# A change to a kernel

A Trainium2 kernel in raw Bass. Each change is traced through the code before it is run; then its result is given, and at the end why.

## The inputs

From the reference program:

~~~python
kernel_name = 'mk_seq_postln_d1_jaxref_r8_7f67aa'
~~~

The reference program's inputs, by name, type and shape:

~~~text
L0_attn_X: float32 [1, 1024, 256]
L0_attn_W_in: float32 [768, 256]
L0_attn_b_in: float32 [768]
L0_attn_W_out: float32 [256, 256]
L0_attn_b_out: float32 [256]
L0_ffn_gate_w: float32 [256, 8]
L0_ffn_fc1_w: float32 [8, 256, 256]
L0_ffn_fc1_b: float32 [8, 256]
L0_ffn_fc2_w: float32 [8, 256, 256]
L0_ffn_fc2_b: float32 [8, 256]
L0_ffn_alpha: float32 [8]
~~~

## The kernel

This version passes the check below. Parts that the changes do not touch are left out, as marked.

~~~python
from contextlib import ExitStack
import numpy as np
import concourse.bass as bass
from concourse import mybir
ALU = mybir.AluOpType
PE, DVE, SP = mybir.EngineType.PE, mybir.EngineType.DVE, mybir.EngineType.SP
BF16 = mybir.dt.bfloat16
I32 = mybir.dt.int32
ACT = mybir.ActivationFunctionType
AX_X = mybir.AxisListType.X
F32 = mybir.dt.float32
F32R = mybir.dt.float32r
P = 128
ROPE_THETA = 10000.0
LN_EPS = 1e-5
NORM_FLOOR = 1e-12
SLOT_TILES = 14
STEPS = 21
W1_SLOTS = 4
ROUTED = 7
DENSE_BEHIND = 3
HELD = SLOT_TILES - 1
GATHERED_FIRST = 5
W2_AFTER_GATHER = {5: (2, 0), 6: (2, 1), 9: (3, 0), 10: (3, 1)}
OUT_LOW = 32
GATE_COLS = 10
X_HIGH, X_LOW = 64, 96
HOT_GROUPS = ((0, 8), (8, 14))
MASKED = -3.0e38
WARM_LOADS = 11
def layer_kernel(nc, x_tok, x_t, w_kv_t, w_q_t, w_out_t, w_out_n, b_rows, b_out, rope_tok, rope_t,
                 columns, tables, expert_w, fc2_b, out, x1_rows, pair_rows):
    _, T, D = x_tok.shape
    S = T * P
    KD = D // P
    E = expert_w.shape[0]
    ROT = 2 * rope_tok.shape[-1]
    HALF = rope_tok.shape[-1]
    NH = S // 512
    TPH = T // NH
    TS = SLOT_TILES
    RT = ROUTED
    FIRST_ROUTED = T - RT
    assert (D, KD, NH, E, T) == (256, 2, 2, 8, 8)
    with ExitStack() as ctx:
        def sb(name, shape, dt=F32):
            return ctx.enter_context(nc.sbuf_tensor(name, shape, dt))
        def sem(name):
            return ctx.enter_context(nc.semaphore(name))
        ps = ctx.enter_context(nc.psum_tensor("ps", [P, 8, 512], F32))
# ... lines 51 to 54 left out
        G = GATE_COLS
# ... lines 56 to 58 left out
        out_stat = sb("out_stat", [P, S], F32R)
# ... lines 60 to 76 left out
        at = [0]
        def table(n):
            at[0] += n
            return tab[:, at[0] - n:at[0]]
# ... lines 81 to 89 left out
        qo_parts = sb("qo_parts", [P, 2 * KD * D + 2 * KD * (D + G)], F32R)
        def weight_part(at, cols):
            return qo_parts[:, at:at + KD * cols].rearrange("p (k d) -> p k d", k=KD)
        wq_hi, wq_lo = weight_part(0, D), weight_part(KD * D, D)
# ... lines 94 to 104 left out
        gT_lo = sb("gT_lo", [P, KD, S], F32R)
# ... lines 106 to 125 left out
        which = sb("which", [P, 2, T])
# ... lines 127 to 161 left out
        held_row = sb("held_row", [P, 1])
# ... lines 163 to 172 left out
        w_step = sb("w_step", [P, STEPS])
        y_plus = sb("y_plus", [P, 2, D])
        x0T = sb("x0T", [P, KD, P])
        g0 = sb("g0", [P, 2, KD, P])
        g = bkv[:].rearrange("p (n k c) -> p n k c", n=2, k=KD)
        w_out_n_sb = y_plus[:]
        w1_now = rT[:].rearrange("p a (b k d) -> p (a b) k d", b=W1_SLOTS // 2, k=KD)
        w2_hi = [part[:].rearrange("p k s -> p (k s)") for part in (fT_hi, fT_lo)]
        w2_lo = [wkv_parts[:].rearrange("p h k d -> p (h k d)"), qo_parts[:, 0:E * D]]
        g_hi, g_lo = (out_stat[:, 2 * D * h:2 * D * (h + 1)].rearrange("p (n c) -> p n c", n=2) for h in range(2))
        xs = early
        token_row = qT[:, 0:RT * P]
        held_hot = wkv[:].rearrange("p k d -> p (k d)")[:, 0:RT * P]
        y_acc = kv[:].rearrange("p t d -> p (t d)")
        def g_flat(half_no):
            return (gT_hi, gT_lo)[half_no][:].bitcast(F32).rearrange("p k s -> p (k s)")
        def xg(i):
            return g_flat(i // 8)[:, (i % 8) * D:(i % 8 + 1) * D]
        def pair(t, k):
            return g_flat(t // 4)[:, (t % 4) * 2 * D + k * D:(t % 4) * 2 * D + (k + 1) * D]
# ... lines 193 to 201 left out
        weight_hi_ok, weight_lo_ok, xT_hi_ok, xT_lo_ok = (
            sem(n) for n in "weight_hi_ok weight_lo_ok xT_hi_ok xT_lo_ok".split())
        WQ_PARTS, WO_PARTS, W2_PARTS = KD, KD + 1, 2 * KD + 1
# ... lines 205 to 208 left out
        a_mm, acol_ok = (sem(n) for n in "a_mm acol_ok".split())
        o_mm, ones_ok, bo_ok, x_gate_lo_ok, z_ok, stats_ok, mv_ok, sd_ok, rstd_ok, shift_ok, x1_ok, x1_pool_ok, sq_ok, x0T_mm, gate_sum_mm, gate_w_ok, x_gate_mm, x_gate_hi_ok, w_gate_mm, w_gate_ok, pad_ok = (
            sem(n) for n in "o_mm ones_ok bo_ok x_gate_lo_ok z_ok stats_ok mv_ok sd_ok rstd_ok shift_ok x1_ok x1_pool_ok sq_ok x0T_mm gate_sum_mm gate_w_ok x_gate_mm x_gate_hi_ok w_gate_mm w_gate_ok pad_ok".split())
        ident0, ident_ok, const_ok, all_ones_ok, earlier_ok = (
            sem(n) for n in "ident0 ident_ok const_ok all_ones_ok earlier_ok".split())
        route, gap_ok, th_ok, wt_ok, alp_sel_ok, alp_of_ok, chosen_ok, base_ok, pos_mm, keys_ok, tile_id_ok, hot_ok, inv_mm, idx_ok, scatter_ok, w_parts_ok, step_w_ok, w_mm, first_ok, w_off_ok, y_off_ok, w_side, b_off_ok, w_step_ok, e_no_ok, passed_ok = (
            sem(n) for n in "route gap_ok th_ok wt_ok alp_sel_ok alp_of_ok chosen_ok base_ok pos_mm keys_ok tile_id_ok hot_ok inv_mm idx_ok scatter_ok w_parts_ok step_w_ok w_mm first_ok w_off_ok y_off_ok w_side b_off_ok w_step_ok e_no_ok passed_ok".split())
        xs_mm, xs_ok, fc1_mm, g_ok, fc2_mm, acc0_ok, y_read, y_ok = (
            sem(n) for n in "xs_mm xs_ok fc1_mm g_ok fc2_mm acc0_ok y_read y_ok".split())
        w2_lo_pool_ok, g_hi_ok, g_lo_ok = (sem(n) for n in "w2_lo_pool_ok g_hi_ok g_lo_ok".split())
        w1_in = [sem(f"w1_in{i}") for i in range(W1_SLOTS)]
        x0T_ok, comb0_ok, comb0T_mm, comb0T_ok, d_fc1_mm, d_g_ok, d_fc2_mm, d_add_ok, token_row_ok, held_row_ok, held_hot_ok, zeros_ok, l_zero, sum2_ok = (
            sem(n) for n in "x0T_ok comb0_ok comb0T_mm comb0T_ok d_fc1_mm d_g_ok d_fc2_mm d_add_ok token_row_ok held_row_ok held_hot_ok zeros_ok l_zero sum2_ok".split())
        stats2_ok, mv2_ok, sd2_ok, rstd2_ok, shift2_ok, out_ok, out_pool_ok, out_dve_ok = (
            sem(n) for n in "stats2_ok mv2_ok sd2_ok rstd2_ok shift2_ok out_ok out_pool_ok out_dve_ok".split())
        def raw(part):
            return part.bitcast(F32)
        def half(n):
            return slice(n * 512, (n + 1) * 512)
        def tile(t):
            return slice(t * P, (t + 1) * P)
        POOL_ROTATES = ((0, 2), (2, 4), (4, 6), (6, 8))
        def pairs(ap):
            return ap.rearrange("p t (c i) -> p t c i", c=2)
        def rotary_product(t0, t1, part, c):
            tiles = slice(t0, t1)
            return (pairs((rot_a, rot_b)[part][:, tiles, :])[:, :, c, :],
                    pairs(kv[:, tiles, 0:ROT])[:, :, c if part == 0 else 1 - c, :], rtok[:, part, tiles, :])
        def rotary_sum(t0, t1, c):
            tiles = slice(t0, t1)
            return (pairs(kv[:, tiles, 0:ROT])[:, :, c, :], pairs(rot_a[:, tiles, :])[:, :, c, :],
                    pairs(rot_b[:, tiles, :])[:, :, c, :])
        EVEN, ODD = slice(0, HALF), slice(HALF, ROT)
        Q_BANK = ((4, 5), (0, 1))
        X0T_BANK = 2
        GATE_W_BANK, X_GATE_BANK = 6, (3, 2)
        SUM_AT, W_GATE_AT, B_GATE_AT = 0, 32, 64
        POS_BANK, INV_BANK = 4, 1
        COMB_BANK = 2
        INV_AT, W_AT = 128, 256
        W_BANK = INV_BANK
        def loaded(engine, row, most, reason, s0=0, s1=STEPS):
            _, values = nc.values_load_multi_w_load_instructions(row[0:1, s0:s1], engines=[engine], min_val=0, max_val=most,
                                                                 skip_runtime_bounds_check_because=reason)
            return list(values)
        XS_BANK, H_BANK, Y_BANK = (0, 2), (3, 6), (5, 7)
        DENSE_BANK = (5, 7, 0, 4, 5, 4, 7, 5, 7)
        POOL_PAIRS = (3, 6)
        PE_PAIRS = (1, 2, 4, 5, 7)
        ACT_TILES = ((0,), (1, 2), (4,), (5,))
        LAST_GROUPS = ((0,), (1, 2), (3, 4), (5, 6), (7,))
        HELD_BANK = (0, 1, 2, 4, 6, 3, 7)
        def summed(t):
            return acc[:, 0, :] if t == 0 else ps[:, HELD_BANK[t - FIRST_ROUTED], 0:D]
        def total(t):
            return z[:, t, :] if t in POOL_PAIRS else summed(t)
        DENSE_AHEAD = E - DENSE_BEHIND
        def dense_expert(n):
            return n if n < DENSE_AHEAD else E + DENSE_AHEAD - n
        DENSE_LAST = (E - 1, E - 2, E - 3)
        def two_experts(j):
            return slice(2 * j * D, (2 * j + 2) * D)
        def w2_of(j, k):
            return wres[:, KD + k, 2 * j:2 * j + 2, :].rearrange("p e d -> p (e d)")
        def w2_low_terms(j, k):
            return w2_lo[k][:, two_experts(j)], w2_of(j, k), raw(w2_hi[k][:, two_experts(j)])
        def load_pairs(queue, t):
            queue.dma_start(g_flat(t // 4)[:, (t % 4) * 2 * D:(t % 4 + 1) * 2 * D],
                            pair_rows.rearrange("(p t k) d -> p (t k d)", t=T, k=2)
                            [:, t * 2 * D:(t + 1) * 2 * D]).then_inc(l_pair[t - FIRST_ROUTED], 16)
        def dense_sum(n):
            return ps[:, DENSE_BANK[n], 0:D]
        def two(bank, i):
            return ps[:, bank[i % 2], 0:D]
        block = ctx.enter_context(nc.Block())
        @block.sync
        def _(sp):
            def load_x_t(c):
                part = slice(c * 256, (c + 1) * 256)
                sp.dma_start(xT[:, :, part], x_t[:, :, part]).then_inc(l_xT[c], 16)
# ... lines 289 to 332 left out
            for j, group in enumerate(LAST_GROUPS):
                if j < len(LAST_GROUPS) - 1:
                    sp.wait_ge(out_ok, ACT_TILES[j][-1] + 1 - sum(t < ACT_TILES[j][-1] for t in POOL_PAIRS))
                    if group[0] in POOL_PAIRS or group[-1] in POOL_PAIRS:
                        sp.wait_ge(out_pool_ok, sum(t <= group[-1] for t in POOL_PAIRS))
# ... lines 338 to 343 left out
        def _(pool):
# ... lines 345 to 387 left out
            g_.tensor_tensor(bo_parts[OUT_LOW:OUT_LOW + 1, 0:D], bo[OUT_LOW:OUT_LOW + 1, 0:D],
                            raw(bo_parts[OUT_LOW:OUT_LOW + 1, 0:D]), ALU.subtract).then_inc(bo_ok, 1)
            pool.wait_ge(bo_ok, 2)
            pool.wait_ge(l_rT, 16)
            pool.wait_ge(rot_ok, len(POOL_ROTATES))
            pool.wait_ge(weight_lo_ok, WO_PARTS + KD)
            pool.wait_ge(q_raw_ok, 1)
            g_.tensor_tensor(qb[EVEN, 1, :], qT[ODD, half(1)], rT[ODD, 1, half(1)], ALU.mult).then_inc(q_other_ok, 1)
# ... lines 396 to 399 left out
            g_.tensor_tensor(gT_lo[:, 0, half(1)], qT[:, half(1)], raw(gT_hi[:, 0, half(1)]),
                            ALU.subtract).then_inc(q_rot_lo1_ok, 1)
            def gather(i):
                g_.indirect_dma_start(out=xg(i), out_offset=None, in_=x1_rows[:, :],
                                      in_offset=bass.IndirectOffsetOnAxis(ap=gather_i[:, i:i + 1], axis=0))\
                  .then_inc(x_in[i], 16)
            def scatter(i):
                pool.wait_ge(y_ok, i + E)
                g_.indirect_dma_start(out=pair_rows[:, :],
                                      out_offset=bass.IndirectOffsetOnAxis(ap=scatter_i[:, i:i + 1], axis=0),
                                      in_=y_acc[:, i * D:(i + 1) * D], in_offset=None)\
                  .then_inc(scattered, 16)
            sides = [0]
            def w_side_of(ins):
                sides[0] += 1
                ins.then_inc(w_side, 1)
                pool.wait_ge(w_side, sides[0])
# ... lines 417 to 419 left out
            g_.iota(token_row.rearrange("p (t c) -> p t c", t=RT), pattern=[[1, RT], [T, P]], base=FIRST_ROUTED,
                    channel_multiplier=0, allow_small_or_imprecise_dtypes=True).then_inc(token_row_ok, 1)
            for j in range(T // 4, T // 2):
                pool.wait_ge(shift_ok, j + 1)
# ... lines 424 to 440 left out
            w_side_of(g_.tensor_copy(w_parts[:, 0, :], w_of[:]))
            w_side_of(g_.tensor_tensor(w_rest[:, 0, :], w_of[:], w_parts[:, 0, :], ALU.subtract))
            w_side_of(g_.tensor_copy(w_parts[:, 1, :], w_rest[:, 0, :]))
            w_side_of(g_.tensor_tensor(w_rest[:, 1, :], w_rest[:, 0, :], w_parts[:, 1, :], ALU.subtract))
            g_.tensor_copy(w_parts[:, 2, :], w_rest[:, 1, :]).then_inc(w_parts_ok, 1)
            pool.wait_ge(x1_stored, 16 * (T // 2))
            pool.wait_ge(idx_ok, 1)
            for i in range(TS):
                if i >= GATHERED_FIRST:
                    pool.wait_ge(xs_ok, i - GATHERED_FIRST + 1)
                gather(i)
                if i in W2_AFTER_GATHER:
                    j, k = W2_AFTER_GATHER[i]
                    pool.wait_ge(weight_hi_ok, W2_PARTS + 2 * j + k + 1)
                    g_.tensor_tensor(*w2_low_terms(j, k), ALU.subtract).then_inc(w2_lo_pool_ok, 1)
            pool.wait_ge(token_row_ok, 1)
            pool.wait_ge(held_row_ok, 1)
            for t in range(RT):
                g_.tensor_scalar(held_hot[:, tile(t)], token_row[:, tile(t)], held_row[:, 0:1], None,
                                 ALU.is_equal).then_inc(held_hot_ok, 1)
            pool.wait_ge(scatter_ok, 1)
            pool.wait_ge(l_zero, 16 * RT)
            for i in range(HELD):
                scatter(i)
            for t in POOL_PAIRS:
                pool.wait_ge(l_pair[t - FIRST_ROUTED], 16)
                g_.tensor_tensor(total(t), pair(t, 0), pair(t, 1), ALU.add).then_inc(pool_pair_ok, 1)
            for t in POOL_PAIRS:
                pool.wait_ge(shift2_ok, 3 if t in LAST_GROUPS[2] else 4)
# ... lines 470 to 472 left out
        def _(act):
            a = nc.scalar
            def x_high(c):
                part = slice(c * 256, (c + 1) * 256)
                act.wait_ge(l_xT[c], 16)
                a.copy(fT_hi[:, :, part], xT[:, :, part]).then_inc(xT_hi_ok, 1)
            for k in range(KD):
                act.wait_ge(l_wkv[k], 16)
                a.copy(wkv_hi[:, k, :], wkv[:, k, :]).then_inc(weight_hi_ok, 1)
                x_high(k)
            x_high(2)
            x_high(3)
            act.wait_ge(l_wq, 16)
            a.copy(wq_hi[:], wq[:]).then_inc(weight_hi_ok, 1)
            def k_square(t):
                act.wait_ge(kv_ok, t + 1)
                a.activation(gT_lo[:, t // TPH, (t % TPH) * D:(t % TPH + 1) * D], kv[:, t, 0:D], ACT.Square,
                             accum_out=ksq[:, t:t + 1]).then_inc(ksq_ok, 1)
            def k_norm(n):
                act.wait_ge(ksq_ok, (n + 1) * TPH)
                q4 = slice(n * TPH, (n + 1) * TPH)
                a.activation(knorm[:, q4], ksq[:, q4], ACT.Sqrt).then_inc(knorm_ok, 1)
            def v_scaled(t):
                act.wait_ge(krec_ok, t // TPH + 1)
                a.activation(z[:, t, :], kv[:, t, D:2 * D], ACT.Copy, scale=krec[:, t:t + 1]).then_inc(vs_ok, 1)
# ... lines 498 to 510 left out
            def q_raw():
                act.wait_ge(q_mm, 3)
                a.activation(qT[:, half(1)], ps[:, Q_BANK[1][0], :], ACT.Identity,
                             bias=bq[:, 0:1]).then_inc(q_raw_ok, 1)
            def q_pass(n):
                act.wait_ge(q_mm, 2 * n + 2)
                a.activation(gT_hi[:, 1, half(n)], ps[:, Q_BANK[n][1], :], ACT.Identity,
                             bias=bq[:, 1:2]).then_inc(q_hi_ok, 1)
            def q_rot_high(n):
                act.wait_ge((q_rot_ok, q_sum1_ok)[n], 1)
                a.copy(gT_hi[:, 0, half(n)], qT[:, half(n)]).then_inc(q_hi_ok, 1)
            for t in range(TPH, T):
                v_scaled(t)
# ... lines 524 to 527 left out
            for k in range(KD):
                act.wait_ge(acol_ok, k + 1)
                a.activation(wo_hi[:, k, :], wout[:, k, :], ACT.Copy, scale=acol[:, k:k + 1]).then_inc(weight_hi_ok, 1)
            def x_gate_high(n):
                act.wait_ge(x_gate_mm, n + 1)
                a.copy(out_stat[X_HIGH:X_HIGH + 2 * G, half(n)],
                       ps[X_HIGH:X_HIGH + 2 * G, X_GATE_BANK[n], :]).then_inc(x_gate_hi_ok, 1)
# ... lines 535 to 540 left out
            def root(j):
                act.wait_ge(mv_ok, 2 * j + 2)
                a.activation(sd[:, 2 * j:2 * j + 2], mv[:, 2 * j:2 * j + 2, 1], ACT.Sqrt,
                             bias=eps[:]).then_inc(sd_ok, 1)
            act.wait_ge(const_ok, 1)
            def normalise(j, src, dst, shifts, done):
                act.wait_ge(shifts, j + 1)
                for t in (2 * j, 2 * j + 1):
                    a.activation(dst[:, t, :], src[:, t, :], ACT.Identity, scale=rstd[:, t:t + 1],
                                 bias=shift[:, t:t + 1]).then_inc(done, 1)
            def square_sum(t):
                act.wait_ge(z_ok, t + 1)
                a.activation(x1[:, t, :], z[:, t, :], ACT.Square, bias=z_gate[:, t, D + E:D + E + 1],
                             accum_out=sq_sum[:, t:t + 1]).then_inc(sq_ok, 1)
            def root_of_sum(j):
                act.wait_ge(sq_ok, 2 * j + 2 - T // 2)
                a.activation(sd[:, 2 * j:2 * j + 2], sq_sum[:, 2 * j:2 * j + 2], ACT.Sqrt, scale=1.0 / D,
                             bias=eps[:]).then_inc(sd_ok, 1)
# ... lines 559 to 564 left out
            act.wait_ge(x0T_mm, 1)
            a.copy(x0T[:], ps[:, X0T_BANK, 0:D].rearrange("p (k c) -> p k c", k=KD)).then_inc(x0T_ok, 1)
            square_sum(6)
            square_sum(7)
            root_of_sum(3)
            a.activation(table_unused[:, 0:1], eps[:], ACT.Gelu)
            def dense_gelu(e):
                act.wait_ge(d_fc1_mm, e + 1 if e < DENSE_AHEAD else DENSE_AHEAD + 1 + DENSE_LAST.index(e))
                if e >= 2:
                    act.wait_ge(d_fc2_mm, e - 1 if e < DENSE_AHEAD else DENSE_AHEAD + 1)
                for m in range(KD):
                    a.activation(g0[:, e % 2, m, :], two(H_BANK, e)[:, tile(m)], ACT.Gelu,
                                 bias=b1[:, e, m:m + 1]).then_inc(d_g_ok, 1)
            def w2_high(j, k):
                a.copy(w2_hi[k][:, two_experts(j)], w2_of(j, k)).then_inc(weight_hi_ok, 1)
            def g_high(s):
                act.wait_ge(g_ok, 2 * s + 2)
                if s >= 2:
                    act.wait_ge(fc2_mm, s - 1)
                a.copy(g_hi[:, s % 2, :], g[:, s % 2, :, :].rearrange("p k c -> p (k c)")).then_inc(g_hi_ok, 1)
            def gelu(s):
                act.wait_ge(fc1_mm, s + 1)
                if s >= 2:
                    act.wait_ge(g_lo_ok, s - 1)
                for m in range(KD):
                    a.activation(g[:, s % 2, m, :], two(H_BANK, s)[:, tile(m)], ACT.Gelu,
                                 bias=b1_flat[:, m:m + KD * (E - 1) + 1][:, bass.ds(b1_at[s], 1)]).then_inc(g_ok, 1)
            def residual(i):
                act.wait_ge(x_in[i], 16)
                a.activation(y_acc[:, i * D:(i + 1) * D], xg(i), ACT.Copy, scale=first[:, i:i + 1]).then_inc(acc0_ok, 1)
# ... lines 595 to 600 left out
            act.wait_ge(comb0T_mm, 1)
            a.copy(comb0T[:], ps[0:E, COMB_BANK, 0:P]).then_inc(comb0T_ok, 1)
            act.wait_ge(l_exp, 16 * (E + 1))
            act.wait_ge(o_mm, T)
# ... lines 605 to 615 left out
            w2_high(3, 1)
            act.wait_ge(b_off_ok, 1)
            b1_at = loaded(mybir.EngineType.Activation, b_off, KD * (E - 1), "counts of E - 1 comparisons")
            act.wait_ge(first_ok, 1)
            residual(0)
            for s in range(STEPS):
                gelu(s)
                if s + 1 < TS:
                    residual(s + 1)
                g_high(s)
            for e in DENSE_LAST:
                dense_gelu(e)
            a.activation(table_unused[:, 1:2], eps[:], ACT.Sqrt)
            def root2(j):
                group = LAST_GROUPS[j]
                part = slice(group[0], group[-1] + 1)
                act.wait_ge(mv2_ok, group[-1] + 1)
                a.activation(sd[:, part], mv[:, part, 1], ACT.Sqrt, bias=eps[:]).then_inc(sd2_ok, 1)
            def normalise2(j):
                act.wait_ge(shift2_ok, j + 1)
                for t in ACT_TILES[j]:
                    a.activation(z[:, t, :], total(t), ACT.Identity, scale=rstd[:, t:t + 1],
                                 bias=shift[:, t:t + 1]).then_inc(out_ok, 1)
# ... lines 639 to 648 left out
        def _(dve):
            v = nc.vector
            def kv_low(k):
                dve.wait_ge(weight_hi_ok, k + 1)
                v.tensor_tensor(wkv_lo[:, k, :], wkv[:, k, :], raw(wkv_hi[:, k, :]),
                                ALU.subtract).then_inc(weight_lo_ok, 1)
            def x_low(c):
                part = slice(c * 256, (c + 1) * 256)
                dve.wait_ge(xT_hi_ok, c + 1)
                v.tensor_tensor(fT_lo[:, :, part], xT[:, :, part], raw(fT_hi[:, :, part]),
                                ALU.subtract).then_inc(xT_lo_ok, 1)
            def kv_out(t):
                dve.wait_ge(kv_mm, t + 1)
                v.tensor_tensor(kv[:, t, :], ps[:, t % 4, :], bkv[:], ALU.add).then_inc(kv_ok, 1)
            def k_reciprocal(n):
                q4 = slice(n * TPH, (n + 1) * TPH)
                dve.wait_ge(knorm_ok, n + 1)
                v.tensor_scalar(kfloor[:, q4], knorm[:, q4], NORM_FLOOR, None, ALU.max).then_inc(kfloor_ok, 1)
                dve.wait_ge(kfloor_ok, n + 1)
                v.reciprocal(krec[:, q4], kfloor[:, q4]).then_inc(krec_ok, 1)
# ... lines 669 to 698 left out
            def q_turn(n, to, fr):
                v.scalar_tensor_tensor(out=qb[to, n, :], in0=ps[fr, Q_BANK[n][0], :], scalar=bq[fr, 0:1],
                                       in1=rT[fr, 1, half(n)], op0=ALU.add, op1=ALU.mult).then_inc(qab_ok, 1)
            def q_straight(n):
                v.scalar_tensor_tensor(out=qa[:, n, :], in0=ps[:, Q_BANK[n][0], :], scalar=bq[:, 0:1],
                                       in1=rT[:, 0, half(n)], op0=ALU.add, op1=ALU.mult).then_inc(qab_ok, 1)
            def q_pass_low(n):
                dve.wait_ge(q_hi_ok, (1, 3)[n])
                v.scalar_tensor_tensor(out=gT_lo[:, 1, half(n)], in0=ps[:, Q_BANK[n][1], :], scalar=bq[:, 1:2],
                                       in1=raw(gT_hi[:, 1, half(n)]), op0=ALU.add,
                                       op1=ALU.subtract).then_inc(q_pass_lo_ok, 1)
            def q_rotate():
                dve.wait_ge(qab_ok, 3)
                v.tensor_tensor(qT[:, half(0)], qa[:, 0, :], qb[:, 0, :], ALU.add).then_inc(q_rot_ok, 1)
# ... lines 713 to 742 left out
            def x_gate_low(n):
                dve.wait_ge(x_gate_hi_ok, n + 1)
                v.tensor_tensor(out_stat[X_LOW:X_LOW + 2 * G, half(n)], ps[X_HIGH:X_HIGH + 2 * G, X_GATE_BANK[n], :],
                                raw(out_stat[X_HIGH:X_HIGH + 2 * G, half(n)]), ALU.subtract).then_inc(x_gate_lo_ok, 1)
# ... lines 747 to 756 left out
            def first_sum(j):
                for t in (2 * j, 2 * j + 1):
                    dve.wait_ge(o_mm, t + 1)
                    v.scalar_tensor_tensor(out=z_gate[:, t, :], in0=acc_gate[:, t, :], scalar=2.0,
                                           in1=ps[:, 4 + t % 4, 0:D + G], op0=ALU.mult, op1=ALU.add).then_inc(z_ok, 1)
            def first_stats(j):
                for t in (2 * j, 2 * j + 1):
                    dve.wait_ge(z_ok, t + 1)
                    v.bn_stats(stats[:, t, :], z[:, t, :]).then_inc(stats_ok, 1)
                for t in (2 * j, 2 * j + 1):
                    dve.wait_ge(stats_ok, t + 1)
                    v.bn_aggr(mv[:, t, :], stats[:, t, :]).then_inc(mv_ok, 1)
            def norm_scales(j, roots, recs, done):
                two = slice(2 * j, 2 * j + 2)
                dve.wait_ge(roots, j + 1)
                v.reciprocal(rstd[:, two], sd[:, two]).then_inc(recs, 1)
                dve.wait_ge(recs, j + 1)
                v.scalar_tensor_tensor(out=shift[:, two], in0=mv[:, two, 0], scalar=-1.0, in1=rstd[:, two],
                                       op0=ALU.mult, op1=ALU.mult).then_inc(done, 1)
            def scales_of_sum(j):
                two = slice(2 * j, 2 * j + 2)
                dve.wait_ge(sd_ok, j + 1)
                v.reciprocal(rstd[:, two], sd[:, two]).then_inc(rstd_ok, 1)
                dve.wait_ge(rstd_ok, j + 1)
                v.tensor_tensor(shift[:, two], z_gate[:, two, D + E], rstd[:, two], ALU.mult).then_inc(shift_ok, 1)
# ... lines 782 to 793 left out
            def step(ins):
                steps[0] += 1
                ins.then_inc(route, 1)
                dve.wait_ge(route, steps[0])
            def per_tile(ap):
                return ap.unsqueeze(2).to_broadcast([P, T, E])
# ... lines 800 to 805 left out
            def largest(k, src):
                step(v.reduce_max(top[:, k, :], src, axis=AX_X))
                step(v.tensor_tensor(hit[:], src, per_tile(top[:, k, :]), ALU.is_equal))
                step(v.tensor_tensor(hit[:], hit[:], order_b, ALU.mult))
                step(v.reduce_max(which[:, k, :], hit[:], axis=AX_X))
                step(v.tensor_tensor(sel[:, k, :, :], order_b, per_tile(which[:, k, :]), ALU.is_equal))
# ... lines 812 to 850 left out
            v.tensor_tensor(tile_id[:], tile_hot[:].unsqueeze(1).to_broadcast([P, 2, TS, 2 * RT]),
                            ids[:].unsqueeze(2).to_broadcast([P, 2, TS, 2 * RT]), ALU.mult).then_inc(tile_id_ok, 1)
            for hot, (i0, i1) in zip(lane_hot, HOT_GROUPS):
                n = i1 - i0
                v.tensor_tensor(hot[:], lane_key[:, :, 0:n], lane_of[:, i0:i1].unsqueeze(1).to_broadcast([P, P, n]),
                                ALU.is_equal).then_inc(hot_ok, 1)
            step(v.scalar_tensor_tensor(out=step_of[:].rearrange("p (k t) -> p k t", k=2),
                                        in0=tile_of[:].rearrange("p (k t) -> p k t", k=2), scalar=1.0 / P,
# ... lines 859 to 864 left out
            dve.wait_ge(scatter_ok, 1)
            v.tensor_scalar(gather_i[:], scatter_i[:], 1, None, ALU.logical_shift_right).then_inc(idx_ok, 1)
            dve.wait_ge(w_parts_ok, 1)
            v.tensor_tensor(step_w[:], step_hot[:].unsqueeze(2).to_broadcast([P, 2 * RT, 3, STEPS]),
                            w_parts[:].rearrange("p c i -> p i c").unsqueeze(3).to_broadcast([P, 2 * RT, 3, STEPS]), ALU.mult).then_inc(step_w_ok, 1)
            dve.wait_ge(e_no_ok, 1)
            v.tensor_scalar(w_off[:], eps_s[:], float(D), None, ALU.mult).then_inc(w_off_ok, 1)
            v.tensor_scalar(b_off[:], eps_s[:], float(KD), None, ALU.mult).then_inc(b_off_ok, 1)
            v.scalar_tensor_tensor(out=y_off[:], in0=eps_s[:], scalar=float(-D), in1=step_at[:],
                                   op0=ALU.mult, op1=ALU.add).then_inc(y_off_ok, 1)
            step(v.tensor_scalar(choice_i[:], scatter_i[:], 1, None, ALU.bitwise_and))
            v.tensor_scalar(first[:], choice_i[:], -1.0, 1.0, ALU.mult, ALU.add).then_inc(first_ok, 1)
            dve.wait_ge(idx_ok, 1)
            v.tensor_copy(held_row[:], gather_i[:, HELD:HELD + 1]).then_inc(held_row_ok, 1)
            def x_evict(i):
                dve.wait_ge(xs_mm, i + 1)
                v.tensor_copy(xs[:, i * D:(i + 1) * D], two(XS_BANK, i)).then_inc(xs_ok, 1)
            def dense_add(n):
                dve.wait_ge(d_fc2_mm, n + 1)
                if n == 0:
                    dve.wait_ge(x1_ok, 1)
                else:
                    dve.wait_ge(d_add_ok, n)
                e = dense_expert(n)
                if n == DENSE_AHEAD:
                    add = v.tensor_tensor(acc[:, 0, :], acc[:, 0, :], dense_sum(n), ALU.add)
                else:
                    add = v.scalar_tensor_tensor(out=acc[:, 0, :], in0=dense_sum(n), scalar=comb0[:, e:e + 1],
                                                 in1=x1[:, 0, :] if n == 0 else acc[:, 0, :], op0=ALU.mult, op1=ALU.add)
                add.then_inc(d_add_ok, 1)
            for n in range(4):
                dense_add(n)
            def w2_low(j, k):
                dve.wait_ge(weight_hi_ok, W2_PARTS + 2 * j + k + 1)
                v.tensor_tensor(*w2_low_terms(j, k), ALU.subtract).then_inc(weight_lo_ok, 1)
            w2_low(0, 0)
            w2_low(0, 1)
            dve.wait_ge(y_off_ok, 1)
            offs = loaded(DVE, y_off, (TS - 1) * D, "step less counts of experts begun, capped at the last tile")
            x_evict(0)
            dense_add(4)
            dve.wait_ge(w_mm, 1)
            v.reduce_sum(w_step[:], ps[:, W_BANK, W_AT:W_AT + 3 * STEPS].rearrange("p (c s) -> p s c", c=3),
                         axis=AX_X).then_inc(w_step_ok, 1)
            x_evict(1)
            dense_add(DENSE_AHEAD)
            x_evict(2)
            dve.wait_ge(w_step_ok, 1)
            dve.wait_ge(l_b2_all, 16)
            def g_low(s):
                dve.wait_ge(g_hi_ok, s + 1)
                if s >= 2:
                    dve.wait_ge(fc2_mm, s - 1)
                v.tensor_tensor(g_lo[:, s % 2, :], g[:, s % 2, :, :].rearrange("p k c -> p (k c)"), raw(g_hi[:, s % 2, :]),
                                ALU.subtract).then_inc(g_lo_ok, 1)
            def y_bias(s):
                dve.wait_ge(fc2_mm, s + 1)
                at_expert = nc.s_assert_within(s * D - offs[s], 0, (E - 1) * D,
                                               skip_runtime_bounds_check_because="a step's expert is the step less its tile")
                v.tensor_tensor(y_plus[:, s % 2, :], two(Y_BANK, s), b2_all[:, bass.ds(at_expert, D)],
                                ALU.add).then_inc(y_read, 1)
            def y_add(s):
                dve.wait_ge(y_read, s + 1)
                dve.wait_ge(acc0_ok, min(s + 1, TS))
                if s >= 1:
                    dve.wait_ge(y_ok, s)
                part = y_acc[:, bass.ds(offs[s], D)]
                v.scalar_tensor_tensor(out=part, in0=y_plus[:, s % 2, :], scalar=w_step[:, s:s + 1], in1=part,
                                       op0=ALU.mult, op1=ALU.add).then_inc(y_ok, 1)
            for s in range(STEPS + 2):
                if s >= 2:
                    y_bias(s - 2)
                if 3 <= s + 2 < TS:
                    x_evict(s + 2)
                if s >= 2:
                    y_add(s - 2)
                if s < STEPS:
                    g_low(s)
                if s < 2:
                    w2_low(1, s)
            def last_stats(t):
                if t == 0:
                    dve.wait_ge(d_add_ok, E + 1)
                elif t in POOL_PAIRS:
                    n = POOL_PAIRS.index(t) + 1
                    dve.wait_ge(pool_pair_ok, n)
                    dve.wait_ge(sum2_ok, n)
                    v.tensor_tensor(total(t), total(t), summed(t), ALU.add).then_inc(d_add_ok, 1)
                    dve.wait_ge(d_add_ok, E + 1 + n)
                else:
                    dve.wait_ge(sum2_ok, len(POOL_PAIRS) + PE_PAIRS.index(t) + 1)
                v.bn_stats(stats[:, t, :], total(t)).then_inc(stats2_ok, 1)
            def last_moments(j):
                for t in LAST_GROUPS[j]:
                    dve.wait_ge(stats2_ok, t + 1)
                    v.bn_aggr(mv[:, t, :], stats[:, t, :]).then_inc(mv2_ok, 1)
            def last_scales(j):
                group = LAST_GROUPS[j]
                part = slice(group[0], group[-1] + 1)
                dve.wait_ge(sd2_ok, j + 1)
                v.reciprocal(rstd[:, part], sd[:, part]).then_inc(rstd2_ok, 1)
                dve.wait_ge(rstd2_ok, j + 1)
                v.scalar_tensor_tensor(out=shift[:, part], in0=mv[:, part, 0], scalar=-1.0, in1=rstd[:, part],
                                       op0=ALU.mult, op1=ALU.mult).then_inc(shift2_ok, 1)
# ... lines 969 to 987 left out
            last_scales(3)
            dve.wait_ge(sd2_ok, len(LAST_GROUPS))
            v.reciprocal(rstd[:, T - 1:T], sd[:, T - 1:T]).then_inc(rstd2_ok, 1)
            dve.wait_ge(rstd2_ok, len(LAST_GROUPS))
            v.tensor_scalar(z[:, T - 1, :], total(T - 1), mv[:, T - 1, 0:1], rstd[:, T - 1:T],
                            ALU.subtract, ALU.mult).then_inc(out_dve_ok, 1)
        @block.tensor
        def _(pe):
            def product(dst, terms, opened=False):
                for k, (lh, ll, rh, rl) in enumerate(terms):
                    nc.tensor.matmul(dst, lh, rh, start=k == 0 and not opened, stop=False)
                    nc.tensor.matmul(dst, lh, rl, start=False, stop=False)
                    last = nc.tensor.matmul(dst, ll, rh, start=False, stop=k == len(terms) - 1)
                return last
            def stay_warm(n, bank=1, at=0):
                for _ in range(n):
                    nc.tensor.matmul(ps[:, bank, at:at + P], raw(ones[:]), raw(ones[:]), start=True, stop=True)
# ... lines 1005 to 1024 left out
            def q_block(n, m):
                bank = Q_BANK[n][m]
                if bank < 4:
                    pe.wait_ge(kv_ok, 4 + bank + 1)
                product(ps[:, bank, :], [(wq_hi[:, k, tile(m)], wq_lo[:, k, tile(m)],
                                          fT_hi[:, k, half(n)], fT_lo[:, k, half(n)]) for k in range(KD)])\
                    .then_inc(q_mm, 1)
            def feature_sum(t):
                pe.wait_ge(vs_ok, t + 1)
                pe.wait_ge(rot_ok, t // 2 + 1)
                for k in range(KD):
                    last = nc.tensor.matmul(ps[:, 2 + k, 0:P], kv[:, t, tile(k)], z[:, t, tile(k)],
                                            start=t == 0, stop=t == T - 1)
                return last
# ... lines 1039 to 1056 left out
            def x_gate(n):
                for k in range(KD):
                    for part in (fT_hi, fT_lo):
                        last = nc.tensor.matmul(ps[0:X_HIGH + 2 * G, X_GATE_BANK[n], :], gate_stat[:, k, :],
                                                part[:, k, half(n)], start=k == 0 and part is fT_hi,
                                                stop=k == KD - 1 and part is fT_lo)
                last.then_inc(x_gate_mm, 1)
# ... lines 1064 to 1069 left out
            def out_bias(t):
                nc.tensor.matmul(ps[:, 4 + t % 4, 0:D + G], out_stat[:, tile(t)], bo_parts[:], start=True, stop=False)
# ... lines 1072 to 1095 left out
            def dense_fc1(e):
                if 2 <= e < DENSE_AHEAD:
                    pe.wait_ge(d_g_ok, 2 * e - 2)
                for m in range(KD):
                    for k in range(KD):
                        last = nc.tensor.matmul(two(H_BANK, e)[:, tile(m)], wres[:, k, e, tile(m)], x0T[:, k, :],
                                                start=k == 0, stop=k == KD - 1)
                last.then_inc(d_fc1_mm, 1)
            def dense_fc2(n):
                if 4 <= n <= DENSE_AHEAD:
                    pe.wait_ge(d_add_ok, (1, 4)[n - 4])
                if n == DENSE_AHEAD:
                    pe.wait_ge(comb0T_ok, 1)
                    nc.tensor.matmul(dense_sum(n), comb0T[:], b2[:], start=True, stop=True).then_inc(d_fc2_mm, 1)
                    return
                e = dense_expert(n)
                pe.wait_ge(d_g_ok, 2 * e + 2 if e < DENSE_AHEAD else 2 * (DENSE_AHEAD + 1 + DENSE_LAST.index(e)))
                for k in range(KD):
                    last = nc.tensor.matmul(dense_sum(n), g0[:, e % 2, k, :], wres[:, KD + k, e, :],
                                            start=k == 0, stop=k == KD - 1)
                last.then_inc(d_fc2_mm, 1)
            flat = chosen[:].rearrange("p t e -> p (t e)")
            def places():
                pe.wait_ge(earlier_ok, 1)
                pe.wait_ge(all_ones_ok, 2)
                pe.wait_ge(z_ok, T)
                pe.wait_ge(chosen_ok, 1)
                nc.tensor.matmul(ps[:, POS_BANK, 0:(RT + 1) * E], earlier[:], flat, start=True, stop=False)
                for back in range(1, RT):
                    nc.tensor.matmul(ps[:, POS_BANK, back * E:RT * E], all_ones[:], flat[:, 0:(RT - back) * E],
                                     start=False, stop=False)
                pe.wait_ge(base_ok, 1)
                nc.tensor.matmul(ps[:, POS_BANK, 0:(RT + 1) * E].rearrange("p (t e) -> p t e", e=E), all_ones[:],
                                 base[:].unsqueeze(1).to_broadcast([P, RT + 1, E]), start=False, stop=True).then_inc(pos_mm, 1)
            def pair_lane(i):
                group = 0 if i < HOT_GROUPS[0][1] else 1
                return lane_hot[group][:, :, i - HOT_GROUPS[group][0]]
            def inverted(group):
                pe.wait_ge(tile_id_ok, 1)
                pe.wait_ge(hot_ok, group + 1)
                for i in range(*HOT_GROUPS[group]):
                    last = nc.tensor.matmul(ps[:, INV_BANK, INV_AT:INV_AT + 2 * TS], pair_lane(i),
                                            tile_id[:, :, :, i].rearrange("p c j -> p (c j)"),
                                            start=i == 0, stop=i == 2 * RT - 1)
                return last
            def step_weights():
                pe.wait_ge(step_w_ok, 1)
                for i in range(2 * RT):
                    last = nc.tensor.matmul(ps[:, W_BANK, W_AT:W_AT + 3 * STEPS], pair_lane(i),
                                            step_w[:, i, :, :].rearrange("p c s -> p (c s)"),
                                            start=i == 0, stop=i == 2 * RT - 1)
                last.then_inc(w_mm, 1)
# ... lines 1148 to 1162 left out
            dense_fc1(4)
            dense_fc2(3)
            step_weights()
            dense_fc2(4)
            pe.wait_ge(w_off_ok, 1)
            e_off = loaded(PE, w_off, (E - 1) * D, "counts of E - 1 comparisons")
            def x_across(i):
                pe.wait_ge(x_in[i], 16)
                if i >= 2:
                    pe.wait_ge(xs_ok, i - 1)
                for k in range(KD):
                    last = nc.tensor.transpose(two(XS_BANK, i)[:, tile(k)], xg(i)[:, tile(k)], ident[:])
                last.then_inc(xs_mm, 1)
            def fc1(s):
                pe.wait_ge(xs_ok, min(s + 1, TS))
                pe.wait_ge(w1_in[s % W1_SLOTS], 16 * (s // W1_SLOTS + 1))
                if s >= 2:
                    pe.wait_ge(g_ok, 2 * s - 2)
                else:
                    pe.wait_ge(d_g_ok, 2 * DENSE_AHEAD)
                at_tile = nc.s_assert_within(s * D - e_off[s], 0, (TS - 1) * D,
                                             skip_runtime_bounds_check_because="a step's tile is the step less its expert")
                x = xs[:, bass.ds(at_tile, D)]
                for m in range(KD):
                    for k in range(KD):
                        last = nc.tensor.matmul(two(H_BANK, s)[:, tile(m)], w1_now[:, s % W1_SLOTS, k, tile(m)], x[:, tile(k)],
                                                start=k == 0, stop=k == KD - 1)
                last.then_inc(fc1_mm, 1)
            def fc2(s):
                pe.wait_ge(g_hi_ok, s + 1)
                pe.wait_ge(g_lo_ok, s + 1)
                pairs_done = min(s, E - 1) // 2 + 1
                pe.wait_ge(weight_lo_ok, W2_PARTS + 2 * min(pairs_done, 2))
                if pairs_done > 2:
                    pe.wait_ge(w2_lo_pool_ok, 2 * pairs_done - 4)
                if s >= 2:
                    pe.wait_ge(y_read, s - 1)
                else:
                    pe.wait_ge(d_add_ok, DENSE_AHEAD + 1)
                now = bass.ds(e_off[s], D)
                product(two(Y_BANK, s), [(g_hi[:, s % 2, tile(k)], g_lo[:, s % 2, tile(k)], w2_hi[k][:, now], w2_lo[k][:, now])
                                         for k in range(KD)]).then_inc(fc2_mm, 1)
            pe.wait_ge(comb0T_ok, 1)
            dense_fc2(DENSE_AHEAD)
            pe.wait_ge(d_add_ok, 3)
            x_across(0)
            x_across(1)
            for s in range(STEPS):
                fc1(s)
                if s + 2 < TS:
# ... lines 1213 to 1219 left out
            def from_held(t):
                alone = t in POOL_PAIRS
                held = nc.tensor.matmul(summed(t), held_hot[:, tile(t - FIRST_ROUTED)], y_acc[:, HELD * D:(HELD + 1) * D],
                                        start=True, stop=alone)
                if alone:
                    held.then_inc(sum2_ok, 1)
            pe.wait_ge(g_ok, 2 * STEPS)
            dense_fc1(DENSE_LAST[1])
            pe.wait_ge(y_read, STEPS - 1)
            dense_fc2(DENSE_AHEAD + 1)
            dense_fc1(DENSE_LAST[2])
            pe.wait_ge(held_hot_ok, RT)
            pe.wait_ge(y_ok, STEPS)
            for t in (1, 2, 3, 4):
                from_held(t)
            pe.wait_ge(y_read, STEPS)
            dense_fc2(DENSE_AHEAD + 2)
            pe.wait_ge(d_add_ok, DENSE_AHEAD + 2)
            dense_fc2(DENSE_AHEAD + 3)
            for t in (5, 6):
                from_held(t)
# ... lines 1241 to 1246 left out
def kernel(**inputs):
# ... lines 1248 to 1251 left out
    S, D = x.shape
    T, KD, ROT = S // P, D // P, D // 2
    def blocks(m):
        return m.reshape(-1, P, m.shape[-1]).transpose(1, 0, 2)
# ... lines 1256 to 1271 left out
    E = a["ffn_gate_w"].shape[1]
# ... lines 1273 to 1283 left out
    on = steps[:, None] - later[None, :] + 1
    def everywhere(row):
        return np.broadcast_to(np.asarray(row, dtype=np.float32).reshape(-1), (P, np.size(row)))
# ... lines 1287 to 1308 left out
    for name, value in arrays.items():
        value = np.ascontiguousarray(value)
        send[f"in_{name}"] = value
        args.append(nc.dram_tensor(f"in_{name}", value.shape, F32, kind="ExternalInput").ap())
    out = nc.dram_tensor("out", (S, D), F32, kind="ExternalOutput")
    scratch = [nc.dram_tensor(name, shape, F32, kind="Internal").ap()
# ... lines 1315 to 1319 left out
~~~

## The check

Each version is built for the chip and then run in the instruction-level simulator with its race detector on. The run must end, and the outputs must be finite and agree with the reference within bounds. A version can fail by a data race, a semaphore race, a deadlock, NaN or inf, wrong values, a read of memory that it has not written, or a refusal by the build. The simulator fills memory that was never written with NaN and refuses most reads of bytes that still belong to an earlier tile.

## Change 1, to the kernel above

~~~diff
--- before.py
+++ after.py
@@ -21,7 +21,9 @@
 DENSE_BEHIND = 3
 HELD = SLOT_TILES - 1
 GATHERED_FIRST = 5
-W2_AFTER_GATHER = {5: (2, 0), 6: (2, 1), 9: (3, 0), 10: (3, 1)}
+G_PARTS = 3
+W2_IN_STEP = ((1, 0), (1, 1), (2, 0), (2, 1), (3, 0), (3, 1))
+ACT_EVICTS = (3, 4, 5, 6, 7, 8)
 OUT_LOW = 32
 GATE_COLS = 10
 X_HIGH, X_LOW = 64, 96
@@ -179,7 +181,16 @@
         w1_now = rT[:].rearrange("p a (b k d) -> p (a b) k d", b=W1_SLOTS // 2, k=KD)
         w2_hi = [part[:].rearrange("p k s -> p (k s)") for part in (fT_hi, fT_lo)]
         w2_lo = [wkv_parts[:].rearrange("p h k d -> p (h k d)"), qo_parts[:, 0:E * D]]
-        g_hi, g_lo = (out_stat[:, 2 * D * h:2 * D * (h + 1)].rearrange("p (n c) -> p n c", n=2) for h in range(2))
+        gT_lo_flat = gT_lo[:].rearrange("p k s -> p (k s)")
+        def g_part(h, s):
+            if s % G_PARTS < 2:
+                at = (2 * h + s % G_PARTS) * D
+                return out_stat[:, at:at + D]
+            return gT_lo_flat[:, (TS + h - 8) * D:(TS + h - 7) * D]
+        def g_hi(s):
+            return g_part(0, s)
+        def g_lo(s):
+            return g_part(1, s)
         xs = early
         token_row = qT[:, 0:RT * P]
         held_hot = wkv[:].rearrange("p k d -> p (k d)")[:, 0:RT * P]
@@ -215,7 +226,7 @@
             sem(n) for n in "route gap_ok th_ok wt_ok alp_sel_ok alp_of_ok chosen_ok base_ok pos_mm keys_ok tile_id_ok hot_ok inv_mm idx_ok scatter_ok w_parts_ok step_w_ok w_mm first_ok w_off_ok y_off_ok w_side b_off_ok w_step_ok e_no_ok passed_ok".split())
         xs_mm, xs_ok, fc1_mm, g_ok, fc2_mm, acc0_ok, y_read, y_ok = (
             sem(n) for n in "xs_mm xs_ok fc1_mm g_ok fc2_mm acc0_ok y_read y_ok".split())
-        w2_lo_pool_ok, g_hi_ok, g_lo_ok = (sem(n) for n in "w2_lo_pool_ok g_hi_ok g_lo_ok".split())
+        xs_act_ok, g_hi_ok, g_lo_ok = (sem(n) for n in "xs_act_ok g_hi_ok g_lo_ok".split())
         w1_in = [sem(f"w1_in{i}") for i in range(W1_SLOTS)]
         x0T_ok, comb0_ok, comb0T_mm, comb0T_ok, d_fc1_mm, d_g_ok, d_fc2_mm, d_add_ok, token_row_ok, held_row_ok, held_hot_ok, zeros_ok, l_zero, sum2_ok = (
             sem(n) for n in "x0T_ok comb0_ok comb0T_mm comb0T_ok d_fc1_mm d_g_ok d_fc2_mm d_add_ok token_row_ok held_row_ok held_hot_ok zeros_ok l_zero sum2_ok".split())
@@ -266,6 +277,11 @@
         def dense_expert(n):
             return n if n < DENSE_AHEAD else E + DENSE_AHEAD - n
         DENSE_LAST = (E - 1, E - 2, E - 3)
+        def wait_evicted(engine, n):
+            by_act = sum(i < n for i in ACT_EVICTS)
+            engine.wait_ge(xs_ok, n - by_act)
+            if by_act:
+                engine.wait_ge(xs_act_ok, by_act)
         def two_experts(j):
             return slice(2 * j * D, (2 * j + 2) * D)
         def w2_of(j, k):
@@ -447,17 +463,8 @@
             pool.wait_ge(idx_ok, 1)
             for i in range(TS):
                 if i >= GATHERED_FIRST:
-                    pool.wait_ge(xs_ok, i - GATHERED_FIRST + 1)
+                    wait_evicted(pool, i - GATHERED_FIRST + 1)
                 gather(i)
-                if i in W2_AFTER_GATHER:
-                    j, k = W2_AFTER_GATHER[i]
-                    pool.wait_ge(weight_hi_ok, W2_PARTS + 2 * j + k + 1)
-                    g_.tensor_tensor(*w2_low_terms(j, k), ALU.subtract).then_inc(w2_lo_pool_ok, 1)
-            pool.wait_ge(token_row_ok, 1)
-            pool.wait_ge(held_row_ok, 1)
-            for t in range(RT):
-                g_.tensor_scalar(held_hot[:, tile(t)], token_row[:, tile(t)], held_row[:, 0:1], None,
-                                 ALU.is_equal).then_inc(held_hot_ok, 1)
             pool.wait_ge(scatter_ok, 1)
             pool.wait_ge(l_zero, 16 * RT)
             for i in range(HELD):
@@ -579,9 +586,9 @@
                 a.copy(w2_hi[k][:, two_experts(j)], w2_of(j, k)).then_inc(weight_hi_ok, 1)
             def g_high(s):
                 act.wait_ge(g_ok, 2 * s + 2)
-                if s >= 2:
-                    act.wait_ge(fc2_mm, s - 1)
-                a.copy(g_hi[:, s % 2, :], g[:, s % 2, :, :].rearrange("p k c -> p (k c)")).then_inc(g_hi_ok, 1)
+                if s >= G_PARTS:
+                    act.wait_ge(fc2_mm, s - G_PARTS + 1)
+                a.copy(g_hi(s), g[:, s % 2, :, :].rearrange("p k c -> p (k c)")).then_inc(g_hi_ok, 1)
             def gelu(s):
                 act.wait_ge(fc1_mm, s + 1)
                 if s >= 2:
@@ -622,6 +629,9 @@
                 gelu(s)
                 if s + 1 < TS:
                     residual(s + 1)
+                if s + 2 in ACT_EVICTS:
+                    act.wait_ge(xs_mm, s + 3)
+                    a.copy(xs[:, (s + 2) * D:(s + 3) * D], two(XS_BANK, s + 2)).then_inc(xs_act_ok, 1)
                 g_high(s)
             for e in DENSE_LAST:
                 dense_gelu(e)
@@ -909,13 +919,16 @@
             x_evict(1)
             dense_add(DENSE_AHEAD)
             x_evict(2)
+            dve.wait_ge(token_row_ok, 1)
+            dve.wait_ge(held_row_ok, 1)
+            v.tensor_scalar(held_hot[:, 0:RT * P], token_row, held_row[:, 0:1], None, ALU.is_equal).then_inc(held_hot_ok, 1)
             dve.wait_ge(w_step_ok, 1)
             dve.wait_ge(l_b2_all, 16)
             def g_low(s):
                 dve.wait_ge(g_hi_ok, s + 1)
-                if s >= 2:
-                    dve.wait_ge(fc2_mm, s - 1)
-                v.tensor_tensor(g_lo[:, s % 2, :], g[:, s % 2, :, :].rearrange("p k c -> p (k c)"), raw(g_hi[:, s % 2, :]),
+                if s >= G_PARTS:
+                    dve.wait_ge(fc2_mm, s - G_PARTS + 1)
+                v.tensor_tensor(g_lo(s), g[:, s % 2, :, :].rearrange("p k c -> p (k c)"), raw(g_hi(s)),
                                 ALU.subtract).then_inc(g_lo_ok, 1)
             def y_bias(s):
                 dve.wait_ge(fc2_mm, s + 1)
@@ -934,14 +947,14 @@
             for s in range(STEPS + 2):
                 if s >= 2:
                     y_bias(s - 2)
-                if 3 <= s + 2 < TS:
+                if 3 <= s + 2 < TS and s + 2 not in ACT_EVICTS:
                     x_evict(s + 2)
+                if s < STEPS:
+                    g_low(s)
                 if s >= 2:
                     y_add(s - 2)
-                if s < STEPS:
-                    g_low(s)
-                if s < 2:
-                    w2_low(1, s)
+                if s < len(W2_IN_STEP):
+                    w2_low(*W2_IN_STEP[s])
             def last_stats(t):
                 if t == 0:
                     dve.wait_ge(d_add_ok, E + 1)
@@ -1169,12 +1182,12 @@
             def x_across(i):
                 pe.wait_ge(x_in[i], 16)
                 if i >= 2:
-                    pe.wait_ge(xs_ok, i - 1)
+                    wait_evicted(pe, i - 1)
                 for k in range(KD):
                     last = nc.tensor.transpose(two(XS_BANK, i)[:, tile(k)], xg(i)[:, tile(k)], ident[:])
                 last.then_inc(xs_mm, 1)
             def fc1(s):
-                pe.wait_ge(xs_ok, min(s + 1, TS))
+                wait_evicted(pe, min(s + 1, TS))
                 pe.wait_ge(w1_in[s % W1_SLOTS], 16 * (s // W1_SLOTS + 1))
                 if s >= 2:
                     pe.wait_ge(g_ok, 2 * s - 2)
@@ -1192,15 +1205,13 @@
                 pe.wait_ge(g_hi_ok, s + 1)
                 pe.wait_ge(g_lo_ok, s + 1)
                 pairs_done = min(s, E - 1) // 2 + 1
-                pe.wait_ge(weight_lo_ok, W2_PARTS + 2 * min(pairs_done, 2))
-                if pairs_done > 2:
-                    pe.wait_ge(w2_lo_pool_ok, 2 * pairs_done - 4)
+                pe.wait_ge(weight_lo_ok, W2_PARTS + 2 * pairs_done)
                 if s >= 2:
                     pe.wait_ge(y_read, s - 1)
                 else:
                     pe.wait_ge(d_add_ok, DENSE_AHEAD + 1)
                 now = bass.ds(e_off[s], D)
-                product(two(Y_BANK, s), [(g_hi[:, s % 2, tile(k)], g_lo[:, s % 2, tile(k)], w2_hi[k][:, now], w2_lo[k][:, now])
+                product(two(Y_BANK, s), [(g_hi(s)[:, tile(k)], g_lo(s)[:, tile(k)], w2_hi[k][:, now], w2_lo[k][:, now])
                                          for k in range(KD)]).then_inc(fc2_mm, 1)
             pe.wait_ge(comb0T_ok, 1)
             dense_fc2(DENSE_AHEAD)
@@ -1228,7 +1239,7 @@
             pe.wait_ge(y_read, STEPS - 1)
             dense_fc2(DENSE_AHEAD + 1)
             dense_fc1(DENSE_LAST[2])
-            pe.wait_ge(held_hot_ok, RT)
+            pe.wait_ge(held_hot_ok, 1)
             pe.wait_ge(y_ok, STEPS)
             for t in (1, 2, 3, 4):
                 from_held(t)
~~~

### Trace

1. The hunks, in order.
- Constants: `W2_AFTER_GATHER` goes; `G_PARTS = 3`, `W2_IN_STEP` and `ACT_EVICTS` come in.
- `g_hi`/`g_lo` become functions: three parts, the third in `gT_lo`.
- Semaphore `w2_lo_pool_ok` is replaced by `xs_act_ok`.
- `wait_evicted` splits a count over `xs_ok` and `xs_act_ok`.
- Pool: the gather wait changes; the w2 subtractions and the `held_hot` loop go.
- ACT: `g_high` waits three steps back, and ACT evicts tiles 3 to 8 from PSUM into `xs`.
- DVE: one `held_hot` instruction, `g_low` with three parts and moved ahead of `y_add`, six `w2_low` calls.
- PE: `x_across`, `fc1` and `fc2` take the new waits; `held_hot_ok` is awaited at 1.

2. Addresses of the parts. For s%3 of 0 or 1, `at=(2*h + s % G_PARTS) * D`: g_hi is at 0 and 256, g_lo at 512 and 768, within `out_stat` of S=1024 columns. For s%3 = 2, `(TS + h - 8) * D` with TS=14 gives 1536..1791 and 1792..2047 of `gT_lo`, which has KD*S = 2048 columns. Both buffers are F32R, so the matmul operand dtype is unchanged. Do the gathers collide? `xg(i)` for i=8..13 takes `gT_lo` columns 0..1535. No overlap.

3. Earlier users of `gT_lo` 1536..2047 are k=1, half(1): `k_square` and `q_pass_low`, then the output product. ACT passes `act.wait_ge(o_mm, T)` before its step loop, so the products counted by `o_mm` are complete. That closes the printed early side.

4. Reuse among parts. `g_high(3)` waits `fc2_mm >= 1`, so fc2(0) has read slot 0, and fc2(0) itself waited for `g_lo_ok` 1. `g_high(20)` waits 18, so fc2(17), the previous user of slot 2, is finished. `g_low` repeats the wait. The source `g[:, s % 2]` still has two slots: `gelu(s)` waits `g_lo_ok >= s-1`, meaning g_low(s-2) is done, and g_high(s-2) is earlier on ACT with `g_hi_ok` awaited by that g_low. Rotation is ordered.

5. `wait_evicted` counts. For n=1..3, by_act=0 and `xs_ok` must reach n. For n=5 (tiles 0..4), by_act=2 and `xs_ok>=3`: DVE tiles 0, 1, 2 and ACT tiles 3, 4. For n=10, by_act=6 and `xs_ok>=4`, the fourth being tile 9. For n=14: 6 and 8, and DVE evicts 0, 1, 2, 9..13, which is 8. Each semaphore has one incrementing engine in queue order, so the counts name the right tiles. A left-out wait on the old `xs_ok` count above 8 cannot be checked; none is printed.

6. ACT evictions. At s=1 ACT runs gelu(1), residual(2), then waits `xs_mm >= 4` and copies bank 2 into tile 3. PE reaches x_across(3) after fc1(1), needing only tiles 0 and 1 from DVE. At s=6 it takes tile 8 from bank 0 on `xs_mm >= 9`; x_across(8) needs tiles 0..6, and tile 6 was evicted at s=4. PSUM collisions: x_across(i) rewrites a bank only after tile i-2 is evicted, and DVE's tile 9 uses the other bank from ACT's tile 8. The skill's PSUM page lets ScalarE read PSUM, and the fp32 copy into SBUF is legal. ACT's first `xs` write comes through `xs_mm` 4 and PE's `xs_ok` 2, after DVE's tile 1 eviction.

7. Deadlock through DVE order? At s=2 DVE runs y_bias(0), g_low(2), y_add(0), w2_low(2,0). g_low(2) needs g_high(2), which needs fc1(2) and ACT's tile 4, neither of which awaits `y_ok`. fc2(s) needs `y_read >= s-1`, from y_bias, which is still first in the iteration. y_add needs `acc0_ok`, and those residuals depend on gathers that no longer sit behind Pool arithmetic. Pool scatters follow all gathers. No cycle appears; PE lines 1213 to 1219 are left out, so fc2's exact place is unseen.

8. Weight counts. fc2(2) and fc2(3) wait W2_PARTS+4: `w2_low(1,0)` and `(1,1)` run at s=0 and 1. fc2(4) waits +6, from s=2 and 3; fc2(6) waits +8, from s=4 and 5. Each is posted before DVE can need that fc2. `w2_high(3, 1)` precedes ACT's loop, so `weight_hi_ok` is met.

9. `y_plus` with the new order: y_bias(s) overwrites the slot that y_add(s-2) read. y_add(s-1), one iteration before, waited `y_ok >= s-1`, which is y_add(s-2) complete. Closed.

10. `held_hot` on DVE: 896 columns, within `wkv`'s 1024; `token_row` and `held_row` are awaited by their semaphores, and `held_row[:, 0:1]` is a legal pointer scalar on the same start quadrant. PE's wait of 1 matches one increment.

11. The late side of `gT_lo` 1536..2047. `pair(7,k)` and `load_pairs(queue, 7)` use `g_flat(1)` at `(7 % 4) * 2 * D` = 1536..2047, exactly the third part. The last user is s=20, since 20%3 = 2. What separates fc2(20)'s read from that DMA's write? The DMA needs the scattered rows. The last scatter, i=12, waits `y_ok >= 12 + E` = 20, which is y_add(19). On DVE that stands at loop index 21, before y_bias(20) at index 22, which alone waits `fc2_mm >= 21`. y_add(19) implies fc2(19) and g_low(20), but not fc2(20). The chain scatter(12), `scattered`, load of tile 7 therefore does not include fc2(20).

12. Could another wait order it? The callers of `load_pairs` are in left-out lines, on SP or at ACT's end. ACT passes `dense_gelu` of the last experts first; their dense_fc1(6) follows `pe.wait_ge(g_ok, 2 * STEPS)`, late on PE, where matmuls finish in program order, and would cover fc2(20) if that is issued earlier. SP has no such printed wait. Before the change the region held no step data at that time, so `scattered` was enough and no wait on fc2(20) was required.

13. Weighing. Slot rotation, eviction counts, weight counts and `held_hot` hold. The one access without a closing printed line is the load of pair tile 7 into `gT_lo` 1536..2047 while fc2(20) may still read its third part. If SP issues that load after `scattered` alone, the race detector should report it; an ACT issue behind the dense gelus would order it. The forecast leans to a data race, with real doubt because the issuing lines are unseen.

Verdict before the run: it fails with a data race (chance of passing: 42 in 100).

### Result

The version failed with a data race.

~~~text
RaceCondition: Single-core race (core 0)
WRITE(gT_lo) without proper synchronization with prior op READ(gT_lo) which is PE instruction #479, but this WRITE is only synchronized with PE instructions through #477. The current op is SDMA packets on HWDGE queue of SP (qSPDynamicHW) engines 0,1,2,3,4,5,6,7,8,9,10,11,12,13,14,15 (#64 on engine 0).
Prior Instruction I-3263 :  PE Matmult out=[dt.float32@ps_set+2560:[[4096, 128], [1, 256]]] in=[dt.float32r@wkv_parts_set:R[PE_tmp_3261][[2048, 128], [1, 256]], dt.float32r@gT_lo_set+1536:[[2048, 128], [1, 128]]] start_tensor_calc=False stop_tensor_calc=False tile_size=(128, 128) tile_position=(0, 0) 
Current Instruction I-268 :  SP DMACopy out=[dt.float32@gT_lo_set+1536:[[2048, 128], [1, 512]]] in=[dt.float32@pair_rows_set+3584:[[4096, 128], [1, 512]]] queue=qSPDynamicHW mode=Copy oob_is_err=True cce_op=AluOpType.bypass single_packet=False ant_dge_precooked=True  update:S[l_pair7]+=16
~~~

## Trying a fix

Step 11 found it: SP's `l_pair7` DMA writes 512 columns of `gT_lo` from 1536 while fc2(20), PE #479 into bank 5 (2560), reads them; the order reaches only #477. The repair makes `load_pairs` await `fc2_mm` at `STEPS` for tile 7, whichever queue issues it.

~~~diff
--- before.py
+++ after.py
@@ -290,4 +290,6 @@
             return w2_lo[k][:, two_experts(j)], w2_of(j, k), raw(w2_hi[k][:, two_experts(j)])
         def load_pairs(queue, t):
+            if t == T - 1:
+                queue.wait_ge(fc2_mm, STEPS)
             queue.dma_start(g_flat(t // 4)[:, (t % 4) * 2 * D:(t % 4 + 1) * 2 * D],
                             pair_rows.rearrange("(p t k) d -> p (t k d)", t=T, k=2)
~~~

`fc2_mm` reaches 21 only when fc2(20) is complete, and fc2(20) awaited `g_hi_ok` and `g_lo_ok` at 21, so every access to the third part precedes the load. No printed line makes fc2(20) depend on tile 7's pairs. Deadlock would need a weight load behind this wait in SP's left-out lines, which is unlikely. A later fault that the race hid is the larger doubt. Chance of passing: 88 in 100.

The patched version passed the check.

The run confirms that the added wait at 21 orders tile 7's load after fc2(20) and that no deadlock or later fault was hidden; the patched version was not run on a chip. That no weight load stands behind the wait was a guess at SP's left-out lines. The patch cures the fault. It gives up the overlap of that load with the last fc2. Letting scatter(12) wait for `y_ok` 21 would also order it, holding back a scatter, provided that the load awaits that scatter through `scattered`, as step 11 supposes; SP's line for that wait is left out.

## Why change 1 failed

Before the change both halves of `g_hi` and `g_lo` lay in `out_stat`, which no pair load fills, so waiting for the scattered rows was enough. The deciding rule, that a write needs an ordering with the prior read of the same bytes, comes from the message. The Trainium skill's architecture page calls unsynced access to the same memory a real hazard, so a chip could compute fc2(20) from pair rows; not run.

The trace in hindsight. The forecast was right. Step 11 decided it: "The chain scatter(12), `scattered`, load of tile 7 therefore does not include fc2(20)". Step 12's open doubt, whether SP or ACT issues the load, is settled by `qSPDynamicHW`; that issuing code was left out, so the forecast kept a guess there. Step 7 left fc2's exact place unseen, and step 3 relied on `o_mm` covering products partly left out; the patched version keeps both arrangements and ran clean in the simulator.

To carry over. When a rotating buffer is extended into memory that a DMA or another engine later refills, find the last loop trip that uses the borrowed slot, and check that the wait chain before the refill covers that trip's reader, not only the trip before it.
